# A change to a kernel

A Trainium2 kernel in raw Bass. Each change is traced through the code before it is run; then its result is given, and at the end why.

## The inputs

The reference program's inputs, by name, type and shape:

~~~text
x: float32 [8, 56, 512]
ctx_4096: float32 [8, 1500, 512]
mask_BxSxS2_ff0: float32 [8, 56, 1500]
g_xattn: float32 [1]
g_ffn: float32 [1]
L0_xattn_wq: float32 [512, 4096]
L0_xattn_wk: float32 [512, 1024]
L0_xattn_wv: float32 [512, 1024]
L0_xattn_wo: float32 [4096, 512]
L0_ffn_A: float32 [4, 16, 512]
L0_ffn_B: float32 [4, 512, 16]
L0_ffn_Wr: float32 [4, 512]
~~~

## The kernel

This version passes the check below. Parts that the changes do not touch are left out, as marked.

~~~python
from contextlib import ExitStack
import numpy as np
import concourse.bass as bass
from concourse import mybir
from concourse.alu_op_type import AluOpType as ALU
ACT = mybir.ActivationFunctionType
F32 = mybir.dt.float32
F32R = mybir.dt.float32r
AX_X = mybir.AxisListType.X
P = 128
B, SQ, D = 8, 56, 512
SK = 1500
HKV, REP, DH = 8, 4, 128
DC = D // P
HALF = DH // 2
TOK = B * SQ
ROWS = 2 * SQ
NTT = TOK // ROWS
HALVES = REP // 2
GQ = REP * SQ
GW = REP * DH
ST = 125
NT = SK // ST
SC = 500
NC = SK // SC
CT = SC // ST
PAIR = 2 * DH
VT = NT // 2
PT = NT // 2
STAGE = 3
STAGES = NT // STAGE
BANK = 512
RING = 2
PT_SLOTS = 3
EXPERTS, RANK = 4, 16
ER = EXPERTS * RANK
LORA_SCALE = 16.0 / float(np.sqrt(16.0))
EPS = 1e-5
LOWEST = -3.4e38
PASSES = ((0, 0), (1, 0), (0, 1))
V_AHEAD = 4
V_REST = VT - V_AHEAD
SCORES = HALVES * NC
K_ITEMS = HKV * NC
SV_ITEMS = HKV * SCORES + (HKV // 2) * VT
T_ITEMS = HKV * PT + NT
PE_STEP = {
# ... lines 48 to 53 left out
    "last": "S0 S1 S2 S3 S4 S5 T0 T1 T2 PV0 T3 PV1 T4 PV2 T5 PV3 PV4 PV5",
    "first": ("C0 C1 C2 V00 C3 V01 C4 K00 C5 K01 K02 C6 K03 V10 C7 V11 C8 K10 C9 K11 C10 K12 C11 K13 V20 K20 K21 "
              "K22 K23 V21 V30 V31"),
}
ACT_STEP = {
# ... lines 59 to 62 left out
    "last": "wo0 exp0 exp1 attn0 T0 T1 T2 T3 T4 T5 out",
    "first": "C0 C1 C2 C3 V0 C4 C5 C6 swap0 C7 V1 C8 C9 K0 C10 C11 swap1 Q K1 swap2 V2 K2 V3",
}
DVE_STEP = {
# ... lines 67 to 72 left out
    "last": "mask0 mask1 mask2 max0 mask3 mask4 mask5 max1 inv T0 T1 T2 T3 T4 T5 out",
    "first": "C0 C1 C2 C3 V0 C4 C5 C6 cos0 sin0 C7 V1 rot0 C8 C9 C10 C11 cos1 sin1 rot1 Q cos2 sin2 V2 rot2 V3",
}
def step_kind(g, last):
    return ("last" if last else "turn") if g == HKV - 1 else ("odd" if g % 2 else "even")
def tasks(order):
    for word in order.split():
        what = word.rstrip("0123456789")
        digits = word[len(what):]
        numbers = tuple(int(x) for x in digits) if what in ("K", "V") else (int(digits),) if digits else (0,)
        yield what, numbers
def t_fills(table, kind):
    return [(what, n) for what, (n, *_) in tasks(table[kind]) if what in ("C", "T")]
def t_place(kind, what, n):
    fills = t_fills(PE_STEP, kind)
    assert fills == t_fills(ACT_STEP, kind) == t_fills(DVE_STEP, kind)
    return fills.index((what, n))
def f32(ap):
    return ap.bitcast(F32)
def k_item(b, g, c=0):
    return b * K_ITEMS + g * NC + c
def sv_item(b, g, i=0):
    return b * SV_ITEMS + (V_AHEAD + (g // 2) * (2 * SCORES + VT) + (g % 2) * (SCORES + V_REST) + i)
def v_fill(g, m):
    return m - (0 if g % 2 else V_AHEAD)
def t_item(b, g, j, last):
    return b * T_ITEMS + (NT + g * PT + t_place(step_kind(g, last), "T", j))
def c_item(b, m):
    return b * T_ITEMS + (NT + (HKV - 1) * PT + t_place("turn", "C", m))
def wait_apart(eng, sem, value, passed):
    eng.wait_ge(sem, value)
    eng.sem_inc(passed, 1)
class Shared:
    def __init__(self, nc, ctx):
        def sb(name, shape, dt=F32):
            return ctx.enter_context(nc.sbuf_tensor(name, shape, dt))
        def sem(name):
            return ctx.enter_context(nc.semaphore(name))
        self.ident = sb("ident", [P, P])
        self.w = [[sb(f"{n}_{h}", [P, DC, HKV * DH], F32R) for h in ("hi", "lo")] for n in ("wk", "wv")]
        self.stage = sb("stage", [P, 2, STAGE * D])
        self.tables = sb("k_tables", [P, 2, SK])
        self.mask_t = sb("mask_t", [ROWS, SK])
        self.head_rows = sb("head_rows", [P, B, REP, SQ])
        self.k_work = sb("k_work", [P, max(4 * SC, REP * D)])
        self.attn = sb("attn", [P, 2, GQ])
        self.stage_loaded = [sem(f"stage_loaded{i}") for i in range(2)]
        self.tables_loaded, self.mask_loaded = sem("k_tables_loaded"), sem("mask_loaded")
        self.w_hi, self.w_lo = sem("w_hi_ready"), sem("w_lo_ready")
        self.q_stored = [sem(f"q_stored{i}") for i in range(2)]
        self.attn_stored = [sem(f"attn_stored{i}") for i in range(2)]
        self.attn_loaded = [sem(f"attn_loaded{i}") for i in range(2)]
# ... lines 125 to 127 left out
    def output_operands(self, context_halves):
        heads = dict(u=2, h=REP)
        self.attn_s = [half[:, :, :].rearrange("p c s -> p (c s)")[:, 0:2 * REP * TOK].rearrange(
            "p (u h b s) -> p u h b s", b=B, **heads) for half in context_halves]
        self.wo_s = [half[:, :, :].rearrange("p c n -> p (c n)").rearrange("p (u h n) -> p u h n", **heads)
                     for half in self.w[0]]
        self.wo_raw = [flat[:, 0:REP * D].rearrange("p (h n) -> p h n", h=REP)
                       for flat in (self.stage[:, :, :].rearrange("p u n -> p (u n)"), self.k_work[:, :])]
        self.attn_raw = [self.tables[:, :, :].rearrange("p u n -> p (u n)")[:, 0:REP * TOK].rearrange(
            "p (b h s) -> p b h s", b=B, h=REP), self.head_rows[:, :, :, :]]
def context_views(ctx_in):
    return ctx_in.rearrange("b (k t p) d -> b k p t d", k=STAGES, p=ST)
def load_context(nc, sp, shared, ctx_v, b, n):
    sp.dma_start(shared.stage[0:ST, n % 2].rearrange("p (t d) -> p t d", t=STAGE),
                 ctx_v[bass.ds(b, 1), n].rearrange("b p t d -> p (b t) d")).then_inc(shared.stage_loaded[n % 2], 16)
def load_mask(sp, shared, mask, b):
    for r in range(2):
        sp.dma_start(shared.mask_t[r * SQ:(r + 1) * SQ, :],
                     mask[bass.ds(b, 1)].rearrange("b s n -> (b s) n")).then_inc(shared.mask_loaded, 16)
def load_wo(sp, shared, wo, g, u):
    sp.dma_start(shared.wo_raw[u], wo.rearrange("(g h p) n -> g p h n", h=REP, p=P)[bass.ds(g, 1)].rearrange(
        "g p h n -> p (g h) n")).then_inc(shared.wo_loaded[u], 16)
def load_attn(sp, shared, attn_dram, g, u):
    sp.dma_start(shared.attn_raw[u].rearrange("p b h s -> p (b h s)"),
                 attn_dram[bass.ds(g, 1)].rearrange("g p b n -> p (g b n)")).then_inc(shared.attn_loaded[u], 16)
def query_part(nc, ctx, shared, x, wq, wk, wv, ctx_in, mask, q_cos, q_sin, k_cos, k_sin, q_dram):
    ident, w, stage = shared.ident, shared.w, shared.stage
    w_hi, w_lo, q_stored = shared.w_hi, shared.w_lo, shared.q_stored
    def sb(name, shape, dt=F32):
        return ctx.enter_context(nc.sbuf_tensor(name, shape, dt))
    def sem(name):
        return ctx.enter_context(nc.semaphore(name))
    x_tok = sb("q_x_tok", [ROWS, NTT, D])
    stats = sb("q_stats", [ROWS, NTT, 6])
    mv = sb("q_mv", [ROWS, NTT, 2])
    var = sb("q_var", [ROWS, NTT])
    std = sb("q_std", [ROWS, NTT])
    rstd = sb("q_rstd", [ROWS, NTT])
    xn = sb("q_xn", [ROWS, NTT, D])
    xT = [sb(f"xT_{n}", [P, DC, TOK], F32R) for n in ("hi", "lo")]
    wq_raw = sb("wq_raw", [P, 2, DC, GW])
    wq_s = [sb(f"wq_{n}", [P, 2, DC, GW], F32R) for n in ("hi", "lo")]
    cos_t = sb("q_cos_t", [P, SQ])
    sin_t = sb("q_sin_t", [P, SQ])
    q_swap = sb("q_swap", [P, 2, B, SQ])
    q_part = sb("q_part", [P, 2, B, SQ])
    q_rot = [sb("q_rot", [P, B, REP, SQ]), shared.head_rows]
    xT_banks = ctx.enter_context(nc.psum_tensor("xT_banks", [P, DC, BANK], F32))
    q_banks = ctx.enter_context(nc.psum_tensor("q_banks", [P, REP, BANK], F32))
    sp_passed = sem("q_sp_passed")
    x_loaded, tables_loaded = [sem(f"x_loaded{t}") for t in range(NTT)], sem("q_tables_loaded")
    wq_loaded = [sem(f"wq_loaded{i}") for i in range(2)]
    wq_first = [sem(f"wq_first{h}") for h in range(REP)]
    first_hi, first_lo = sem("wq_first_hi_ready"), sem("wq_first_lo_ready")
    cleared, ident_ready = sem("ident_cleared"), sem("ident_ready")
    stats_ready, mv_ready, var_ready, std_ready, rstd_ready, xn_ready = (
        sem(f"q_{n}_ready") for n in ("stats", "mv", "var", "std", "rstd", "xn"))
    xT_banked, xT_hi, xT_lo = sem("xT_banked"), sem("xT_hi_ready"), sem("xT_lo_ready")
    wq_hi, wq_lo = sem("wq_hi_ready"), sem("wq_lo_ready")
    q_ready, q_free, q_swapped, q_sined, q_rotated = (
        sem(n) for n in ("q_ready", "q_free", "q_swapped", "q_sined", "q_rotated"))
    swap_free = sem("q_swap_free")
    x_v = x.rearrange("(t b) s d -> (b s) t d", t=NTT)
    wq_v = wq.rearrange("(c p) n -> p c n", p=P)
    w_v = [m.rearrange("(c p) n -> c p n", p=P) for m in (wk, wv)]
    pairs = HKV // 2
    heads2 = 2 * REP
    block = ctx.enter_context(nc.Block())
    @block.sync
    def _(sp):
        for u in range(2):
            sp.sem_inc(q_stored[u], 16)
        for counted in (wq_hi, wq_lo):
            sp.sem_inc(counted, 1)
        sp.sem_inc(wq_loaded[0], 16)
        for t in range(NTT):
            sp.dma_start(x_tok[:, t, :], x_v[:, t]).then_inc(x_loaded[t], 16)
        for h in range(REP):
            head = slice(h * DH, (h + 1) * DH)
            sp.dma_start(wq_raw[:, 0, :, head], wq_v[:, :, head]).then_inc(wq_first[h], 16)
        sp.dma_start(cos_t[:, :], q_cos).then_inc(tables_loaded, 16)
        sp.dma_start(sin_t[:, :], q_sin).then_inc(tables_loaded, 16)
        sp.dma_start(wq_raw[:, 1], wq_v[:, :, GW:2 * GW]).then_inc(wq_loaded[1], 16)
        for n in range(2):
            sp.dma_start(stage[:, n, 0:HKV * DH], w_v[n][0]).then_inc(shared.stage_loaded[n], 16)
        def two_groups(i, last):
            for u in range(2):
                if not last:
                    sp.wait_ge(wq_hi, i * 2 + (u + 1))
                    wait_apart(sp, wq_lo, i * 2 + (u + 1), sp_passed)
                    src = wq_v[:, :, bass.ds(i * (2 * GW) + (2 + u) * GW, GW)]
                    sp.dma_start(wq_raw[:, u], src).then_inc(wq_loaded[u], 16)
                wait_apart(sp, w_lo, i * 2 + (u + 1), sp_passed)
                if not last:
                    sp.dma_start(stage[:, u, 0:HKV * DH],
                                 w_v[u][bass.ds(i + 1, 1)].rearrange("c p n -> p (c n)")).then_inc(shared.stage_loaded[u], 16)
                else:
                    load_context(nc, sp, shared, context_views(ctx_in), 0, u)
                wait_apart(sp, q_rotated, i * heads2 + (u + 1) * REP, sp_passed)
                dst = q_dram[bass.ds(i * 2 + u, 1)].rearrange("g p b n -> p (g b n)")
                sp.dma_start(dst, q_rot[u][:, :, :, :].rearrange("p b h s -> p (b h s)")).then_inc(q_stored[u], 16)
        sp.wait_ge(first_lo, REP)
        with sp.Fori(0, pairs - 1) as i:
            two_groups(i, False)
        for n, table in enumerate((k_cos, k_sin)):
            sp.dma_start(shared.tables[:, n], table).then_inc(shared.tables_loaded, 16)
        load_mask(sp, shared, mask, 0)
        two_groups(pairs - 1, True)
        sp.wait_ge(q_stored[0], 16 * (pairs + 1))
    @block.gpsimd
    def _(pool):
        nc.gpsimd.memset(ident[:, :], 0.0).then_inc(cleared, 1)
        pool.wait_ge(cleared, 1)
        nc.gpsimd.affine_select(out=ident[:, :], in_=ident[:, :], compare_op=ALU.not_equal, fill=1.0,
                                base=0, pattern=[[-1, P]], channel_multiplier=1).then_inc(ident_ready, 1)
        def wq_low(n, u):
            pool.wait_ge(wq_hi, n + 1)
            nc.gpsimd.tensor_tensor(wq_s[1][:, u], wq_raw[:, u], f32(wq_s[0][:, u]), ALU.subtract).then_inc(wq_lo, 1)
        def two_groups(i, last):
            for u in range(2):
                if not (last and u == 1):
                    wq_low(i * 2 + (u + 1), 1 - u)
                pool.wait_ge(w_hi, i * 2 + (u + 1))
                nc.gpsimd.tensor_tensor(w[u][1][:, bass.ds(i, 1), :], stage[:, u:u + 1, 0:HKV * DH],
                                        f32(w[u][0][:, bass.ds(i, 1), :]), ALU.subtract).then_inc(w_lo, 1)
        for h in range(REP):
            head = slice(h * DH, (h + 1) * DH)
            pool.wait_ge(first_hi, h + 1)
            nc.gpsimd.tensor_tensor(wq_s[1][:, 0, :, head], wq_raw[:, 0, :, head], f32(wq_s[0][:, 0, :, head]),
                                    ALU.subtract).then_inc(first_lo, 1)
        with pool.Fori(0, pairs - 1) as i:
            two_groups(i, False)
        two_groups(pairs - 1, True)
    @block.scalar
    def _(act):
        act.wait_ge(var_ready, 1)
        nc.scalar.activation(std[:, :], var[:, :], ACT.Sqrt).then_inc(std_ready, 1)
        def split_wq(n, u):
            act.wait_ge(wq_loaded[u], (n - u) * 8 + 16)
            nc.scalar.activation(wq_s[0][:, u], wq_raw[:, u], ACT.Copy).then_inc(wq_hi, 1)
        for c in range(DC):
            head = slice(c * DH, (c + 1) * DH)
            act.wait_ge(wq_first[c], 16)
            nc.scalar.activation(wq_s[0][:, 0, :, head], wq_raw[:, 0, :, head], ACT.Copy).then_inc(first_hi, 1)
            act.wait_ge(xT_banked, c + 1)
            nc.scalar.activation(xT[0][:, c, :], xT_banks[:, c, 0:TOK], ACT.Copy).then_inc(xT_hi, 1)
        def two_groups(i, last):
            for u in range(2):
                if not (last and u == 1):
                    split_wq(i * 2 + (u + 1), 1 - u)
                for hh in range(REP):
                    act.wait_ge(q_ready, i * heads2 + (u * REP + hh + 1))
                    act.wait_ge(swap_free, i * heads2 + (u * REP + hh + 1))
                    for lo in range(2):
                        nc.scalar.activation(
                            q_swap[lo * HALF:(lo + 1) * HALF, hh % 2].rearrange("p b s -> p (b s)"),
                            q_banks[(1 - lo) * HALF:(2 - lo) * HALF, hh, 0:TOK], ACT.Copy).then_inc(q_swapped, 1)
                    if hh == (0 if last and u == 1 else 2):
                        act.wait_ge(shared.stage_loaded[u], i * 16 + 16)
                        nc.scalar.activation(w[u][0][:, bass.ds(i, 1), :], stage[:, u:u + 1, 0:HKV * DH],
                                             ACT.Copy).then_inc(w_hi, 1)
        with act.Fori(0, pairs - 1) as i:
            two_groups(i, False)
        two_groups(pairs - 1, True)
    @block.tensor
    def _(pe):
        pe.wait_ge(ident_ready, 1)
        for c in range(DC):
            for t in range(NTT):
                if c == 0:
                    pe.wait_ge(xn_ready, t + 1)
                mm = nc.tensor.transpose(xT_banks[:, c, t * ROWS:(t + 1) * ROWS], xn[:, t, c * P:(c + 1) * P],
                                         ident[0:ROWS, 0:ROWS])
            mm.then_inc(xT_banked, 1)
        def two_groups(i):
            for u in range(2):
                pe.wait_ge(wq_lo, i * 2 + (u + 1))
                for hh in range(REP):
                    pe.wait_ge(q_free, i * heads2 + (u * REP + hh + 1))
                    if u == 0:
                        pe.wait_ge(first_lo, hh + 1)
                    for c in range(DC):
                        if u == 0 and hh == 0:
                            pe.wait_ge(xT_lo, c + 1)
                        for n, (a, m) in enumerate(PASSES):
                            mm = nc.tensor.matmul(q_banks[:, hh, 0:TOK], wq_s[a][:, u, c, hh * DH:(hh + 1) * DH],
                                                  xT[m][:, c, :], start=(c == 0 and n == 0),
                                                  stop=(c == DC - 1 and n == len(PASSES) - 1))
                    mm.then_inc(q_ready, 1)
        with pe.Fori(0, pairs) as i:
            two_groups(i)
    @block.vector
    def _(dve):
        dve.sem_inc(q_free, REP)
        dve.sem_inc(swap_free, 2)
        for t in range(NTT):
            dve.wait_ge(x_loaded[t], 16)
            nc.vector.bn_stats(stats[:, t], x_tok[:, t]).then_inc(stats_ready, 1)
        for t in range(NTT):
            dve.wait_ge(stats_ready, t + 1)
            nc.vector.bn_aggr(mv[:, t], stats[:, t]).then_inc(mv_ready, 1)
        dve.wait_ge(mv_ready, NTT)
        nc.vector.tensor_scalar(var[:, :], mv[:, :, 1], EPS, None, ALU.add).then_inc(var_ready, 1)
        dve.wait_ge(std_ready, 1)
        nc.vector.reciprocal(rstd[:, :], std[:, :]).then_inc(rstd_ready, 1)
        dve.wait_ge(rstd_ready, 1)
        for t in range(NTT):
            nc.vector.tensor_scalar(xn[:, t], x_tok[:, t], mv[:, t, 0:1], rstd[:, t:t + 1],
                                    ALU.subtract, ALU.mult).then_inc(xn_ready, 1)
        for c in range(DC):
            dve.wait_ge(xT_hi, c + 1)
            nc.vector.tensor_tensor(xT[1][:, c, :], xT_banks[:, c, 0:TOK], f32(xT[0][:, c, :]),
                                    ALU.subtract).then_inc(xT_lo, 1)
        dve.wait_ge(tables_loaded, 32)
        cos_b = cos_t[:, None, :].broadcast_to([P, B, SQ])
        sin_b = sin_t[:, None, :].broadcast_to([P, B, SQ])
        def two_groups(i):
            for u in range(2):
                dve.wait_ge(q_stored[u], i * 16 + 16)
                for hh in range(REP):
                    n = u * REP + hh
                    s = hh % 2
                    dve.wait_ge(q_swapped, i * (2 * heads2) + 2 * (n + 1))
                    nc.vector.tensor_tensor(q_part[:, s], q_banks[:, hh, 0:TOK].rearrange("p (b s) -> p b s", b=B),
                                            cos_b, ALU.mult).then_inc(q_free, 1)
                    nc.vector.tensor_tensor(q_swap[:, s], q_swap[:, s], sin_b, ALU.mult).then_inc(q_sined, 1)
                    dve.wait_ge(q_free, i * heads2 + (REP + n + 1))
                    dve.wait_ge(q_sined, i * heads2 + (n + 1))
                    nc.vector.tensor_tensor(q_rot[u][:, :, hh, :], q_part[:, s], q_swap[:, s],
                                            ALU.add).then_inc(q_rotated, 1)
                    dve.wait_ge(q_rotated, i * heads2 + (n + 1))
                    dve.sem_inc(swap_free, 1)
        with dve.Fori(0, pairs) as i:
            two_groups(i)
def attention_part(nc, ctx, shared, cT, ctx_in, mask, wo, q_dram, inv_dram, attn_dram):
    ident, stage, w, tables, mask_t = shared.ident, shared.stage, shared.w, shared.tables, shared.mask_t
    stage_loaded, attn, attn_stored = shared.stage_loaded, shared.attn, shared.attn_stored
    def sb(name, shape, dt=F32):
        return ctx.enter_context(nc.sbuf_tensor(name, shape, dt))
    def ps(name, n):
        return ctx.enter_context(nc.psum_tensor(name, [P, n, BANK], F32))
    def sem(name):
        return ctx.enter_context(nc.semaphore(name))
    def halves(name, shape):
        return [sb(f"{name}_{h}", shape, F32R) for h in ("hi", "lo")]
    v = halves("v", [ST, NT, PAIR])
    k = halves("k", [P, SK])
    k_swap, k_rot = (shared.k_work[:, n * 2 * SC:(n + 1) * 2 * SC].rearrange("p (s n) -> p s n", s=2) for n in range(2))
    prob = [sb(f"prob{h}", [ROWS, SK]) for h in range(HALVES)]
    pT = sb("pT", [ST, PT_SLOTS, 2, 2, GQ], F32R)
    q_raw = sb("q_raw", [P, 2, GQ])
    q = halves("q", [P, GQ])
    chunk_max = sb("chunk_max", [ROWS, HALVES, NC])
    neg_max = sb("neg_max", [ROWS, HALVES])
    row_sum = sb("row_sum", [ROWS, HALVES])
    inv_sum = sb("inv_sum", [ROWS, HALVES])
    inv_b = sb("inv_b", [P, GQ])
    o_lo = sb("o_lo", [P, GQ])
    o_sum = sb("o_sum", [P, GQ])
    k_banks, sv_banks, t_banks, o_banks = ps("k_banks", RING), ps("sv_banks", RING), ps("t_banks", RING), ps("o_banks", RING)
    q_loaded = [sem(f"q_loaded{i}") for i in range(2)]
    sp_passed, dve_passed = sem("sp_passed"), sem("dve_passed")
    sv_ready, sv_free, v_hi = sem("sv_ready"), sem("sv_free"), sem("v_hi_ready")
    k_ready, k_swapped, k_free, k_sined, k_rotated, k_hi, k_lo = (
        sem(n) for n in ("k_ready", "k_swapped", "k_free", "k_sined", "k_rotated", "k_hi_ready", "k_lo_ready"))
    t_ready, t_hi, t_free = sem("t_ready"), sem("t_hi_ready"), sem("t_free")
    o_ready, o_lo_copied, o_free, attn_ready = sem("o_ready"), sem("o_lo_copied"), sem("o_free"), sem("attn_ready")
    inv_stored, inv_loaded = sem("inv_stored"), sem("inv_loaded")
    max_ready, p_ready, inv_ready = sem("max_ready"), sem("p_ready"), sem("inv_ready")
    q_hi, q_lo = sem("q_hi_ready"), sem("q_lo_ready")
    w_loads = DC
    c_loads = STAGES // 2
    ctx_v = context_views(ctx_in)
    steps2 = HKV // 2
    def c_stage_ready(eng, b, m):
        n = m // STAGE
        eng.wait_ge(stage_loaded[n % 2], b * (16 * c_loads) + 16 * (w_loads + n // 2 + 1))
    def c_tile(m):
        return stage[0:ST, (m // STAGE) % 2, (m % STAGE) * D:(m % STAGE + 1) * D]
    block = ctx.enter_context(nc.Block())
    @block.sync
    def _(sp):
        def load_q(b, g):
            sp.dma_start(q_raw[:, g % 2], q_dram[g, :, bass.ds(b, 1)].rearrange("p b n -> p (b n)")).then_inc(q_loaded[g % 2], 16)
        for s in range(2):
            sp.sem_inc(attn_stored[s], 16)
        load_q(0, 0)
        sp.wait_ge(shared.q_stored[1], 16 * (HKV // 2 + 1))
        load_q(0, 1)
        for n in range(2, STAGES):
            sp.wait_ge(t_ready, (n - 1) * STAGE)
            load_context(nc, sp, shared, ctx_v, 0, n)
        def batch(b, last):
            if not last:
                for n in range(2):
                    wait_apart(sp, t_ready, t_item(b, 0, 0, last) + 1, sp_passed)
                    load_context(nc, sp, shared, ctx_v, b + 1, n)
            for g in range(HKV):
                if g == HKV - 1 and not last:
                    for n in range(2, STAGES):
                        wait_apart(sp, t_ready, c_item(b, (n - 1) * STAGE - 1) + 1, sp_passed)
                        load_context(nc, sp, shared, ctx_v, b + 1, n)
                    wait_apart(sp, sv_free, RING + sv_item(b, g, SCORES), sp_passed)
                    load_mask(sp, shared, mask, b + 1)
                if g == HKV - 1 and last:
                    sp.wait_ge(k_lo, k_item(b, g, NC - 1) + 1)
                    sp.wait_ge(sv_ready, sv_item(b, g - 1, SCORES + v_fill(g - 1, VT - 1)) + 1)
                    for u in range(2):
                        sp.wait_ge(attn_stored[u], 16 * (b * steps2 + 2))
                        load_attn(sp, shared, attn_dram, u, u)
                        if u == 0:
                            load_wo(sp, shared, wo, 1, 1)
                wait_apart(sp, inv_ready, b * (HKV * HALVES) + (g + 1) * HALVES, sp_passed)
                with nc.allow_non_contiguous_dma("224 numbers"):
                    sp.dma_start(inv_dram[g].rearrange("h r -> r h"), inv_sum[:, :]).then_inc(inv_stored, 16)
                wait_apart(sp, inv_stored, b * (16 * HKV) + 16 * (g + 1), sp_passed)
                sp.dma_start(inv_b[:, :], inv_dram[g:g + 1].rearrange("g h r -> g (h r)").broadcast_to([P, GQ])).then_inc(inv_loaded, 16)
                if g + 2 < HKV or not last:
                    wait_apart(sp, q_lo, b * HKV + (g + 1), sp_passed)
                    load_q(b + (g + 2) // HKV, (g + 2) % HKV)
                if g == 1 and last:
                    load_wo(sp, shared, wo, 0, 0)
                wait_apart(sp, attn_ready, b * HKV + (g + 1), sp_passed)
                sp.dma_start(attn_dram[g, :, bass.ds(b, 1)].rearrange("p b n -> p (b n)"), attn[:, g % 2]).then_inc(attn_stored[g % 2], 16)
        with sp.Fori(0, B - 1) as b:
            batch(b, False)
        batch(B - 1, True)
    @block.gpsimd
    def _(pool):
        def k_low(item, s, c):
            pool.wait_ge(k_hi, item + 1)
            nc.gpsimd.tensor_tensor(k[1][:, c * SC:(c + 1) * SC], k_rot[:, s], f32(k[0][:, c * SC:(c + 1) * SC]),
                                    ALU.subtract).then_inc(k_lo, 1)
        for c in range(NC):
            k_low(k_item(0, 0, c), c % 2, c)
        def batch(b, last):
            for g in range(1, HKV + 1 - last):
                for c in range(NC):
                    k_low(k_item(b, g, c), (g * NC + c) % 2, c)
        with pool.Fori(0, B - 1) as b:
            batch(b, False)
        batch(B - 1, True)
        wo_low(nc, pool, nc.gpsimd, shared, 0, 0)
        attn_low(nc, pool, nc.gpsimd, shared, 0, 0)
    @block.scalar
    def _(act):
        def k_exchange(item, s):
            act.wait_ge(k_ready, item + 1)
            if not isinstance(item, int) or item >= 2:
                act.wait_ge(k_rotated, item - 1)
            for lo in range(2):
                nc.scalar.activation(k_swap[lo * HALF:(lo + 1) * HALF, s],
                                     k_banks[(1 - lo) * HALF:(2 - lo) * HALF, s, 0:SC], ACT.Copy).then_inc(k_swapped, 1)
        def k_high(item, s, c):
            act.wait_ge(k_rotated, item + 1)
            nc.scalar.activation(k[0][:, c * SC:(c + 1) * SC], k_rot[:, s], ACT.Copy).then_inc(k_hi, 1)
        def c_high(item, s, m):
            act.wait_ge(t_ready, item + 1)
            nc.scalar.activation(cT[0][:, :, m * ST:(m + 1) * ST],
                                 t_banks[:, s, 0:DC * ST].rearrange("p (c s) -> p c s", c=DC), ACT.Copy).then_inc(t_hi, 1)
        def q_high(b, g):
            n = g % 2
            act.wait_ge(q_loaded[n], b * (16 * steps2) + 16 * (g // 2 + 1))
            nc.scalar.activation(q[0][:, :], q_raw[:, n], ACT.Copy).then_inc(q_hi, 1)
        def v_high(item, m):
            act.wait_ge(sv_ready, item + 1)
            nc.scalar.activation(v[0][:, 2 * m:2 * m + 2, :],
                                 sv_banks[0:ST, m % 2, :].rearrange("p (t n) -> p t n", t=2), ACT.Copy).then_inc(v_hi, 1)
        for what, (n, *_) in tasks(ACT_STEP["first"]):
            if what == "Q":
# ... lines 498 to 506 left out
        def step(b, g, last):
            kn = k_item(b, g + 1)
            kind = step_kind(g, last)
            for what, (n, *_) in tasks(ACT_STEP[kind]):
# ... lines 511 to 523 left out
                if what == "out":
                    act.wait_ge(o_ready, b * HKV + (g + 1))
                    nc.scalar.activation(o_lo[:, :], o_banks[:, g % 2, GQ:2 * GQ], ACT.Copy).then_inc(o_lo_copied, 1)
                if what == "wo":
                    wo_high(nc, act, shared, n, n)
# ... lines 529 to 534 left out
                if what == "T":
                    act.wait_ge(t_ready, t_item(b, g, n, last) + 1)
                    nc.scalar.activation(pT[:, n % PT_SLOTS, :, 0, :],
                                         t_banks[0:ST, t_bank, 0:2 * GQ].rearrange("p (t n) -> p t n", t=2),
                                         ACT.Copy).then_inc(t_hi, 1)
        with act.Fori(0, B - 1) as b:
            for g in range(HKV):
# ... lines 542 to 546 left out
        def k_part(item, s, g, c, d, context_item):
            if d == 0:
                pe.wait_ge(k_free, item + 1)
                if context_item is not None:
                    pe.wait_ge(t_free, context_item + (RING + 1))
            for n, (a, m) in enumerate(PASSES):
                mm = nc.tensor.matmul(k_banks[:, s, 0:SC], w[0][a][:, d, g * DH:(g + 1) * DH],
                                      cT[m][:, d, c * SC:(c + 1) * SC], start=(d == 0 and n == 0),
                                      stop=(d == DC - 1 and n == len(PASSES) - 1))
            if d == DC - 1:
                mm.then_inc(k_ready, 1)
# ... lines 558 to 570 left out
        def c_transposes(b, item, s, m):
            pe.wait_ge(t_free, item + 1)
            if m % STAGE == 0:
                c_stage_ready(pe, b, m)
            for d in range(DC):
                mm = nc.tensor.transpose(t_banks[:, s, d * ST:(d + 1) * ST], c_tile(m)[:, d * P:(d + 1) * P],
                                         ident[0:ST, 0:ST])
            mm.then_inc(t_ready, 1)
        def scores(b, g, i):
            h, c = divmod(i, NC)
            if i == 0:
                pe.wait_ge(q_lo, b * HKV + (g + 1))
            pe.wait_ge(sv_free, sv_item(b, g, i) + 1)
            if h == 0:
                pe.wait_ge(k_lo, k_item(b, g, c) + 1)
            for n, (a, m) in enumerate(PASSES):
                mm = nc.tensor.matmul(sv_banks[0:ROWS, i % 2, 0:SC], q[a][:, h * ROWS:(h + 1) * ROWS],
                                      k[m][:, c * SC:(c + 1) * SC], start=(n == 0), stop=(n == len(PASSES) - 1))
            mm.then_inc(sv_ready, 1)
        def transposes(b, g, s, j, last):
            pe.wait_ge(t_free, t_item(b, g, j, last) + 1)
            if j == 0:
                pe.wait_ge(p_ready, b * (HKV * HALVES) + (g + 1) * HALVES)
            for t in range(2):
                for h in range(HALVES):
                    col = t * GQ + h * ROWS
                    mm = nc.tensor.transpose(t_banks[0:ST, s, col:col + ROWS],
                                             prob[h][:, (2 * j + t) * ST:(2 * j + t + 1) * ST], ident[0:ROWS, 0:ROWS])
            mm.then_inc(t_ready, 1)
# ... lines 600 to 647 left out
    def _(dve):
        for ring in (k_free, sv_free, t_free, o_free):
            dve.sem_inc(ring, RING)
        def k_cos_part(item, s, c):
            dve.wait_ge(k_swapped, item * 2 + 2)
            if not isinstance(item, int) or item >= 2:
                dve.wait_ge(k_lo, item - 1)
            nc.vector.tensor_tensor(k_rot[:, s], k_banks[:, s, 0:SC], tables[:, 0, c * SC:(c + 1) * SC],
                                    ALU.mult).then_inc(k_free, 1)
        def k_sin_part(s, c):
            nc.vector.tensor_tensor(k_swap[:, s], k_swap[:, s], tables[:, 1, c * SC:(c + 1) * SC],
                                    ALU.mult).then_inc(k_sined, 1)
        def k_rotate(item, s):
            dve.wait_ge(k_free, item + (RING + 1))
            dve.wait_ge(k_sined, item + 1)
            nc.vector.tensor_tensor(k_rot[:, s], k_rot[:, s], k_swap[:, s], ALU.add).then_inc(k_rotated, 1)
        def c_low(item, s, m):
            dve.wait_ge(t_hi, item + 1)
            dst = slice(m * ST, (m + 1) * ST)
            nc.vector.tensor_tensor(cT[1][:, :, dst], t_banks[:, s, 0:DC * ST].rearrange("p (c s) -> p c s", c=DC),
                                    f32(cT[0][:, :, dst]), ALU.subtract).then_inc(t_free, 1)
        def q_low(b, g):
            dve.wait_ge(q_hi, b * HKV + (g + 1))
            nc.vector.tensor_tensor(q[1][:, :], q_raw[:, g % 2], f32(q[0][:, :]), ALU.subtract).then_inc(q_lo, 1)
        def v_low(item, m):
            dve.wait_ge(v_hi, item + 1)
            nc.vector.tensor_tensor(v[1][:, 2 * m:2 * m + 2, :], sv_banks[0:ST, m % 2, :].rearrange("p (t n) -> p t n", t=2),
                                    f32(v[0][:, 2 * m:2 * m + 2, :]), ALU.subtract).then_inc(sv_free, 1)
# ... lines 676 to 689 left out
        def step(b, g, last):
# ... lines 691 to 694 left out
            for what, (n, *_) in tasks(DVE_STEP[kind]):
# ... lines 696 to 704 left out
                if what == "max":
                    dve.wait_ge(sv_free, sv_item(b, g, (n + 1) * NC) + RING)
                    nc.vector.tensor_reduce(neg_max[:, n:n + 1], chunk_max[:, n, :], AX_X, ALU.max,
                                            negate=True).then_inc(max_ready, 1)
                if what == "inv":
                    for h in range(HALVES):
# ... lines 711 to 729 left out
                if what == "out":
                    dve.wait_ge(o_lo_copied, b * HKV + (g + 1))
                    nc.vector.tensor_tensor(o_sum[:, :], o_banks[:, g % 2, 0:GQ], o_lo[:, :], ALU.add).then_inc(o_free, 1)
                    dve.wait_ge(o_free, b * HKV + (RING + g + 1))
                    dve.wait_ge(inv_loaded, b * (16 * HKV) + 16 * (g + 1))
                    dve.wait_ge(attn_stored[g % 2], b * (16 * steps2) + 16 * (g // 2 + 1))
                    nc.vector.tensor_tensor(attn[:, g % 2], o_sum[:, :], inv_b[:, :], ALU.mult).then_inc(attn_ready, 1)
        with dve.Fori(0, B - 1) as b:
            for g in range(HKV):
# ... lines 739 to 741 left out
def attn_high(nc, act, shared, n, u):
    act.wait_ge(shared.attn_loaded[u], (n - u) * 8 + 16)
    nc.scalar.activation(shared.attn_s[0][:, u].rearrange("p h b s -> p b h s"), shared.attn_raw[u],
                         ACT.Copy).then_inc(shared.attn_hi, 1)
def wo_high(nc, act, shared, n, u):
    act.wait_ge(shared.wo_loaded[u], (n - u) * 8 + 16)
    nc.scalar.activation(shared.wo_s[0][:, u], shared.wo_raw[u], ACT.Copy).then_inc(shared.wo_hi, 1)
def attn_low(nc, eng, ops, shared, n, u):
    eng.wait_ge(shared.attn_hi, n + 1)
    ops.tensor_tensor(shared.attn_s[1][:, u].rearrange("p h b s -> p b h s"), shared.attn_raw[u],
                      f32(shared.attn_s[0][:, u]).rearrange("p h b s -> p b h s"), ALU.subtract).then_inc(shared.attn_lo, 1)
def wo_low(nc, eng, ops, shared, n, u):
    eng.wait_ge(shared.wo_hi, n + 1)
    ops.tensor_tensor(shared.wo_s[1][:, u], shared.wo_raw[u], f32(shared.wo_s[0][:, u]),
                      ALU.subtract).then_inc(shared.wo_lo, 1)
def output_part(nc, ctx, shared, x, wo, a_in, b_in, wr, g_xattn, g_ffn, attn_dram, out):
    def sb(name, shape, dt=F32):
        return ctx.enter_context(nc.sbuf_tensor(name, shape, dt))
    def sem(name):
        return ctx.enter_context(nc.semaphore(name))
# ... lines 762 to 791 left out
    acc = ctx.enter_context(nc.psum_tensor("acc", [P, NTT, BANK], F32))
    yT_banks = ctx.enter_context(nc.psum_tensor("yT_banks", [P, NTT, BANK], F32))
    sp_passed = sem("o_sp_passed")
# ... lines 795 to 802 left out
        sem(n) for n in ("midT_banked", "midT_ready", "delta_ready", "res_ready", "stored"))
    x_v = x.rearrange("(t b) s d -> (b s) t d", t=NTT)
    out_v = out.rearrange("(t b) s d -> (b s) t d", t=NTT)
    pairs = HKV // 2
    SMALL = 16 * (4 + DC)
    block = ctx.enter_context(nc.Block())
    @block.sync
    def _(sp):
        def two_groups(i):
            for u in range(2):
                sp.wait_ge(shared.attn_lo, i * 2 + (u + 1))
                wait_apart(sp, shared.wo_lo, i * 2 + (u + 1), sp_passed)
                load_wo(sp, shared, wo, i * 2 + (2 + u), u)
                load_attn(sp, shared, attn_dram, i * 2 + (2 + u), u)
        for u in range(2):
            sp.wait_ge(shared.attn_stored[u], 16 * (B * (HKV // 2) + 1))
        two_groups(0)
        sp.dma_start(x_tok[:, :, :], x_v).then_inc(x_loaded, 16)
        with nc.allow_non_contiguous_dma("small operands"):
            sp.dma_start(ar[0:ER, :], a_in.rearrange("e r f -> (e r) f")).then_inc(small_loaded, 16)
            sp.dma_start(ar[ER:ER + EXPERTS, :], wr).then_inc(small_loaded, 16)
            for n, gate in enumerate((g_xattn, g_ffn)):
                sp.dma_start(gate_raw[:, n:n + 1], gate.rearrange("(a n) -> a n", a=1).broadcast_to([ROWS, 1])).then_inc(small_loaded, 16)
            for c in range(DC):
                sp.dma_start(b_raw[:, c], b_in[:, c * P:(c + 1) * P, :].rearrange("e o r -> o e r")).then_inc(small_loaded, 16)
        with sp.Fori(1, pairs - 1) as i:
            two_groups(i)
        for t in range(NTT):
            sp.wait_ge(res_ready, t + 1)
            sp.dma_start(out_v[:, t], res[:, t]).then_inc(stored, 16)
        sp.wait_ge(stored, 16 * NTT)
    @block.gpsimd
    def _(pool):
        nc.gpsimd.memset(earlier[:, :, :, :], 1.0).then_inc(earlier_steps, 1)
        pool.wait_ge(earlier_steps, 1)
        nc.gpsimd.affine_select(out=earlier[:, :, :, :], in_=earlier[:, :, :, :], compare_op=ALU.is_gt, fill=0.0, base=0,
                                pattern=[[0, NTT], [1, EXPERTS], [-1, EXPERTS]], channel_multiplier=0).then_inc(earlier_steps, 1)
    @block.scalar
    def _(act):
        def y_transposed(t):
            act.wait_ge(yT_banked, t + 1)
            nc.scalar.activation(yT[:, t], yT_banks[:, t, 0:DC * ROWS].rearrange("p (c n) -> p c n", c=DC),
                                 ACT.Copy).then_inc(yT_ready, 1)
        wo_high(nc, act, shared, 1, 1)
        attn_high(nc, act, shared, 1, 1)
        with act.Fori(1, pairs) as i:
            for u in range(2):
                act.wait_ge(group_done, i * 2 + (u - 1))
                wo_high(nc, act, shared, i * 2 + u, u)
                attn_high(nc, act, shared, i * 2 + u, u)
        act.wait_ge(small_loaded, SMALL)
        nc.scalar.activation(tanh_g[:, :], gate_raw[:, :], ACT.Tanh).then_inc(tanh_ready, 1)
        def y_std(t):
            act.wait_ge(var_ready, t + 1)
            nc.scalar.activation(std[:, t:t + 1], var[:, t:t + 1], ACT.Sqrt).then_inc(std_ready, 1)
        for t in range(NTT - 1):
            y_std(t)
        y_transposed(0)
        y_transposed(1)
        y_std(NTT - 1)
        y_transposed(2)
        y_transposed(3)
        act.wait_ge(gate_steps, 4)
        nc.scalar.activation(exps[:, :, :], shifted[:, :, :], ACT.Exp).then_inc(exp_ready, 1)
    @block.tensor
    def _(pe):
        def project(t, h, u, first, last):
            for n, (a, m) in enumerate(PASSES):
                mm = nc.tensor.matmul(acc[0:ROWS, t, :],
                                      attn_s[a][:, u, h].rearrange("p b s -> p (b s)")[:, t * ROWS:(t + 1) * ROWS],
                                      wo_s[m][:, u, h, :], start=(first and n == 0),
                                      stop=(last and n == len(PASSES) - 1), skip_group_check=True)
            return mm
        def group(g, u, first=False):
            pe.wait_ge(shared.attn_lo, g + 1)
            pe.wait_ge(shared.wo_lo, g + 1)
            for h in range(REP):
                for t in range(NTT):
                    mm = project(t, h, u, first and h == 0, False)
            mm.then_inc(group_done, 1)
        group(0, 0, True)
        group(1, 1)
        with pe.Fori(1, pairs - 1) as i:
            for u in range(2):
                group(i * 2 + u, u)
        pe.wait_ge(small_loaded, SMALL)
        n = ER + EXPERTS
        for c in range(DC):
            mm = nc.tensor.transpose(yT_banks[:, 0, c * n:(c + 1) * n], ar[:, c * P:(c + 1) * P], ident[0:n, 0:n])
        mm.then_inc(small_banked, 1)
        for c in range(DC):
            mm = nc.tensor.transpose(yT_banks[0:ER, 1, c * P:(c + 1) * P], b_raw[:, c].rearrange("p e r -> p (e r)"), ident[:, :])
        mm.then_inc(small_banked, 1)
        group(HKV - 2, 0)
        pe.wait_ge(shared.attn_lo, HKV)
        pe.wait_ge(shared.wo_lo, HKV)
        for t in range(NTT):
            for h in range(REP):
                mm = project(t, h, 1, False, h == REP - 1)
            mm.then_inc(acc_done, 1)
        pe.wait_ge(small_copied, 2)
        def transpose_y(t):
            pe.wait_ge(yn_ready, t + 1)
            for c in range(DC):
                mm = nc.tensor.transpose(yT_banks[:, t, c * ROWS:(c + 1) * ROWS], yn[:, t, c * P:(c + 1) * P], ident[0:ROWS, 0:ROWS])
            mm.then_inc(yT_banked, 1)
        def mid_and_logits(t):
            pe.wait_ge(yT_ready, t + 1)
            for c in range(DC):
                mm = nc.tensor.matmul(acc[0:ROWS, 0, t * n:(t + 1) * n], yT[:, t, c], arT[:, c, :],
                                      start=(c == 0), stop=(c == DC - 1))
            mm.then_inc(z_banked, 1)
        for t in range(NTT):
            transpose_y(t)
            if t > 0:
                mid_and_logits(t - 1)
        mid_and_logits(NTT - 1)
        pe.wait_ge(mid_ready, 1)
        for t in range(NTT):
            mm = nc.tensor.transpose(yT_banks[0:ER, 0, t * ROWS:(t + 1) * ROWS], mid[:, t].rearrange("p e r -> p (e r)"), ident[0:ROWS, 0:ROWS])
        mm.then_inc(midT_banked, 1)
        pe.wait_ge(midT_ready, 1)
        for t in range(NTT):
            nc.tensor.matmul(acc[0:ROWS, t, :], midT[:, t * ROWS:(t + 1) * ROWS], bT[:, :], start=True, stop=True).then_inc(delta_ready, 1)
    @block.vector
    def _(dve):
        def split_group(n, u):
            wo_low(nc, dve, nc.vector, shared, n, u)
            attn_low(nc, dve, nc.vector, shared, n, u)
# ... lines 932 to 941 left out
        for t in range(NTT):
            dve.wait_ge(acc_done, t + 1)
            nc.vector.scalar_tensor_tensor(out=y[:, t], in0=acc[0:ROWS, t, :], scalar=tanh_g[:, 0:1], in1=x_tok[:, t],
                                           op0=ALU.mult, op1=ALU.add).then_inc(y_ready, 1)
            dve.wait_ge(y_ready, t + 1)
            nc.vector.bn_stats(stats[:, t], y[:, t]).then_inc(stats_ready, 1)
            dve.wait_ge(stats_ready, t + 1)
            nc.vector.bn_aggr(mv[:, t], stats[:, t]).then_inc(mv_ready, 1)
            dve.wait_ge(mv_ready, t + 1)
            nc.vector.tensor_scalar(var[:, t:t + 1], mv[:, t, 1:2], EPS, None, ALU.add).then_inc(var_ready, 1)
            dve.wait_ge(std_ready, t + 1)
            nc.vector.reciprocal(rstd[:, t:t + 1], std[:, t:t + 1]).then_inc(rstd_ready, 1)
            dve.wait_ge(rstd_ready, t + 1)
            nc.vector.tensor_scalar(yn[:, t], y[:, t], mv[:, t, 0:1], rstd[:, t:t + 1], ALU.subtract, ALU.mult).then_inc(yn_ready, 1)
        dve.wait_ge(z_banked, NTT)
        nc.vector.tensor_copy(z[:, :, :], acc[0:ROWS, 0, 0:NTT * (ER + EXPERTS)].rearrange("p (t n) -> p t n", t=NTT)).then_inc(z_ready, 1)
# ... lines 958 to 967 left out
        dve.wait_ge(earlier_steps, 2)
        nc.vector.tensor_tensor(ties[:, :, :, :], ties[:, :, :, :], earlier[:, :, :, :], ALU.mult).then_inc(gate_steps, 1)
        dve.wait_ge(gate_steps, 5)
        nc.vector.tensor_tensor(beats[:, :, :, :], beats[:, :, :, :], ties[:, :, :, :], ALU.add).then_inc(gate_steps, 1)
        dve.wait_ge(gate_steps, 6)
        nc.vector.tensor_reduce(rank[:, :, :], beats[:, :, :, :], AX_X, ALU.add).then_inc(gate_steps, 1)
        dve.wait_ge(gate_steps, 7)
        dve.wait_ge(exp_ready, 1)
        nc.vector.scalar_tensor_tensor(out=gates[:, :, :], in0=rank[:, :, :], scalar=2.0, in1=exps[:, :, :],
                                       op0=ALU.is_lt, op1=ALU.mult).then_inc(gate_steps, 1)
        dve.wait_ge(gate_steps, 8)
        nc.vector.tensor_reduce(total[:, :], gates[:, :, :], AX_X, ALU.add).then_inc(gate_steps, 1)
        dve.wait_ge(gate_steps, 9)
        nc.vector.reciprocal(inv_total[:, :], total[:, :]).then_inc(gate_steps, 1)
        dve.wait_ge(gate_steps, 10)
        nc.vector.scalar_tensor_tensor(out=gates[:, :, :], in0=gates[:, :, :], scalar=LORA_SCALE,
                                       in1=inv_total[:, :, None].broadcast_to([ROWS, NTT, EXPERTS]),
                                       op0=ALU.mult, op1=ALU.mult).then_inc(gate_steps, 1)
        dve.wait_ge(gate_steps, 11)
        nc.vector.tensor_tensor(mid[:, :, :, :], z[:, :, 0:ER].rearrange("p t (e r) -> p t e r", e=EXPERTS),
                                gates[:, :, :, None].broadcast_to([ROWS, NTT, EXPERTS, RANK]), ALU.mult).then_inc(mid_ready, 1)
        dve.wait_ge(midT_banked, 1)
        nc.vector.tensor_copy(midT[:, :], yT_banks[0:ER, 0, 0:TOK]).then_inc(midT_ready, 1)
        for t in range(NTT):
            dve.wait_ge(delta_ready, t + 1)
            nc.vector.scalar_tensor_tensor(out=res[:, t], in0=acc[0:ROWS, t, :], scalar=tanh_g[:, 1:2], in1=y[:, t],
                                           op0=ALU.mult, op1=ALU.add).then_inc(res_ready, 1)
def flamingo_block(nc, x, ctx_in, mask, g_xattn, g_ffn, wq, wk, wv, wo, a_in, b_in, wr,
                   q_cos, q_sin, k_cos, k_sin, out):
    q_dram = nc.dram_tensor("q_by_head", (HKV, P, B, GQ), F32).ap()
    attn_dram = nc.dram_tensor("attn_by_head", (HKV, P, B, GQ), F32).ap()
    inv_dram = nc.dram_tensor("inv_by_head", (HKV, HALVES, ROWS), F32).ap()
    with ExitStack() as whole:
        shared = Shared(nc, whole)
        with ExitStack() as ctx:
            query_part(nc, ctx, shared, x, wq, wk, wv, ctx_in, mask, q_cos, q_sin, k_cos, k_sin, q_dram)
        cT = [whole.enter_context(nc.sbuf_tensor(f"cT_{h}", [P, DC, SK], F32R)) for h in ("hi", "lo")]
# ... lines 1005 to 1009 left out
def rotary_tables(positions, scale):
    inv_freq = (1.0 / np.float32(10000.0) ** (np.arange(0, DH, 2, dtype=np.float32) / np.float32(DH))).astype(np.float32)
    ang = (inv_freq[:, None] * np.arange(positions, dtype=np.float32)[None, :]).astype(np.float32)
    cos, sin = np.cos(ang).astype(np.float32), np.sin(ang).astype(np.float32)
    return (np.concatenate([cos, cos]) * np.float32(scale)).astype(np.float32), \
        (np.concatenate([-sin, sin]) * np.float32(scale)).astype(np.float32)
_INS = ['x', 'ctx_4096', 'mask_BxSxS2_ff0', 'g_xattn', 'g_ffn', 'L0_xattn_wq', 'L0_xattn_wk', 'L0_xattn_wv',
        'L0_xattn_wo', 'L0_ffn_A', 'L0_ffn_B', 'L0_ffn_Wr']
_OUTS = [((B, SQ, D), 'float32')]
def kernel(**inputs):
# ... lines 1020 to 1028 left out
    for name, a in given.items():
        arrays[f"in_{name}_dram"] = a
        args.append(nc.dram_tensor(f"in_{name}_dram", a.shape, _mybir.dt.from_np(a.dtype), kind="ExternalInput").ap())
    for i, (shape, dtype) in enumerate(_OUTS):
        dt = _mybir.dt.from_np(_np.dtype(dtype))
        args.append(nc.dram_tensor(f"out_{i}_dram", shape, dt, kind="ExternalOutput").ap())
# ... lines 1035 to 1039 left out
~~~

## The check

Each version is built for the chip and then run in the instruction-level simulator with its race detector on. The run must end, and the outputs must be finite and agree with the reference within bounds. A version can fail by a data race, a semaphore race, a deadlock, NaN or inf, wrong values, a read of memory that it has not written, or a refusal by the build. The simulator fills memory that was never written with NaN and refuses most reads of bytes that still belong to an earlier tile. The race detector takes semaphore waits and drains, with what follows from them, as order. Queue order serves between TensorE's matmuls and transposes, except in the row-tile case below; on another engine it does not order a compute instruction's write after an earlier compute instruction's read, whatever the distance. It also counts as data races, when nothing orders them, two engines on one PSUM bank and 32-partition quadrant, reads included; two matmuls from different row tiles of one tiling mode into one bank and quadrant; and two Pool instructions in which different Q7 cores both read or both write the same 16 partitions, the cores being counted from each operand's start partition. A wait on an engine's compute instruction covers its earlier compute instructions. Most reads of SBUF or PSUM bytes last written under another tensor's name are refused, padding included.

## Change 1, to the kernel above

~~~diff
--- before.py
+++ after.py
@@ -169,8 +169,7 @@
     wq_s = [sb(f"wq_{n}", [P, 2, DC, GW], F32R) for n in ("hi", "lo")]
     cos_t = sb("q_cos_t", [P, SQ])
     sin_t = sb("q_sin_t", [P, SQ])
-    q_swap = sb("q_swap", [P, 2, B, SQ])
-    q_part = sb("q_part", [P, 2, B, SQ])
+    q_sine = sb("q_sine", [P, 2, B, SQ])
     q_rot = [sb("q_rot", [P, B, REP, SQ]), shared.head_rows]
     xT_banks = ctx.enter_context(nc.psum_tensor("xT_banks", [P, DC, BANK], F32))
     q_banks = ctx.enter_context(nc.psum_tensor("q_banks", [P, REP, BANK], F32))
@@ -184,9 +183,8 @@
         sem(f"q_{n}_ready") for n in ("stats", "mv", "var", "std", "rstd", "xn"))
     xT_banked, xT_hi, xT_lo = sem("xT_banked"), sem("xT_hi_ready"), sem("xT_lo_ready")
     wq_hi, wq_lo = sem("wq_hi_ready"), sem("wq_lo_ready")
-    q_ready, q_free, q_swapped, q_sined, q_rotated = (
-        sem(n) for n in ("q_ready", "q_free", "q_swapped", "q_sined", "q_rotated"))
-    swap_free = sem("q_swap_free")
+    q_ready, q_free, q_swapped, q_sined, q_cosined, q_rotated = (
+        sem(n) for n in ("q_ready", "q_free", "q_swapped", "q_sined", "q_cosined", "q_rotated"))
     x_v = x.rearrange("(t b) s d -> (b s) t d", t=NTT)
     wq_v = wq.rearrange("(c p) n -> p c n", p=P)
     w_v = [m.rearrange("(c p) n -> c p n", p=P) for m in (wk, wv)]
@@ -217,15 +215,12 @@
                     wait_apart(sp, wq_lo, i * 2 + (u + 1), sp_passed)
                     src = wq_v[:, :, bass.ds(i * (2 * GW) + (2 + u) * GW, GW)]
                     sp.dma_start(wq_raw[:, u], src).then_inc(wq_loaded[u], 16)
-                wait_apart(sp, w_lo, i * 2 + (u + 1), sp_passed)
+                sp.wait_ge(w_lo, i * 2 + (u + 1))
                 if not last:
                     sp.dma_start(stage[:, u, 0:HKV * DH],
                                  w_v[u][bass.ds(i + 1, 1)].rearrange("c p n -> p (c n)")).then_inc(shared.stage_loaded[u], 16)
                 else:
                     load_context(nc, sp, shared, context_views(ctx_in), 0, u)
-                wait_apart(sp, q_rotated, i * heads2 + (u + 1) * REP, sp_passed)
-                dst = q_dram[bass.ds(i * 2 + u, 1)].rearrange("g p b n -> p (g b n)")
-                sp.dma_start(dst, q_rot[u][:, :, :, :].rearrange("p b h s -> p (b h s)")).then_inc(q_stored[u], 16)
         sp.wait_ge(first_lo, REP)
         with sp.Fori(0, pairs - 1) as i:
             two_groups(i, False)
@@ -271,24 +266,30 @@
             nc.scalar.activation(wq_s[0][:, 0, :, head], wq_raw[:, 0, :, head], ACT.Copy).then_inc(first_hi, 1)
             act.wait_ge(xT_banked, c + 1)
             nc.scalar.activation(xT[0][:, c, :], xT_banks[:, c, 0:TOK], ACT.Copy).then_inc(xT_hi, 1)
-        def two_groups(i, last):
+        def two_groups(i, first, last):
             for u in range(2):
                 if not (last and u == 1):
                     split_wq(i * 2 + (u + 1), 1 - u)
+                act.wait_ge(shared.stage_loaded[u], i * 16 + 16)
+                nc.scalar.activation(w[u][0][:, bass.ds(i, 1), :], stage[:, u:u + 1, 0:HKV * DH],
+                                     ACT.Copy).then_inc(w_hi, 1)
                 for hh in range(REP):
                     act.wait_ge(q_ready, i * heads2 + (u * REP + hh + 1))
-                    act.wait_ge(swap_free, i * heads2 + (u * REP + hh + 1))
+                    act.wait_ge(q_sined, i * heads2 + (u * REP + hh + 1))
                     for lo in range(2):
-                        nc.scalar.activation(
-                            q_swap[lo * HALF:(lo + 1) * HALF, hh % 2].rearrange("p b s -> p (b s)"),
-                            q_banks[(1 - lo) * HALF:(2 - lo) * HALF, hh, 0:TOK], ACT.Copy).then_inc(q_swapped, 1)
-                    if hh == (0 if last and u == 1 else 2):
-                        act.wait_ge(shared.stage_loaded[u], i * 16 + 16)
-                        nc.scalar.activation(w[u][0][:, bass.ds(i, 1), :], stage[:, u:u + 1, 0:HKV * DH],
-                                             ACT.Copy).then_inc(w_hi, 1)
-        with act.Fori(0, pairs - 1) as i:
-            two_groups(i, False)
-        two_groups(pairs - 1, True)
+                        nc.scalar.activation(xT_banks[lo * HALF:(lo + 1) * HALF, hh, 0:TOK],
+                                             q_banks[(1 - lo) * HALF:(2 - lo) * HALF, hh, 0:TOK], ACT.Copy).then_inc(q_swapped, 1)
+                    if hh == 1 and not (first and u == 0):
+                        store_group(i * 2 + (u - 1), 1 - u)
+        def store_group(n, u):
+            act.wait_ge(q_rotated, (n + 1) * REP)
+            act.dma_start(q_dram[bass.ds(n, 1)].rearrange("g p b n -> p (g b n)"),
+                          q_rot[u][:, :, :, :].rearrange("p b h s -> p (b h s)")).then_inc(q_stored[u], 16)
+        two_groups(0, True, False)
+        with act.Fori(1, pairs - 1) as i:
+            two_groups(i, False, False)
+        two_groups(pairs - 1, False, True)
+        store_group(HKV - 1, 1)
     @block.tensor
     def _(pe):
         pe.wait_ge(ident_ready, 1)
@@ -319,7 +320,7 @@
     @block.vector
     def _(dve):
         dve.sem_inc(q_free, REP)
-        dve.sem_inc(swap_free, 2)
+        dve.sem_inc(q_sined, REP)
         for t in range(NTT):
             dve.wait_ge(x_loaded[t], 16)
             nc.vector.bn_stats(stats[:, t], x_tok[:, t]).then_inc(stats_ready, 1)
@@ -347,16 +348,16 @@
                 for hh in range(REP):
                     n = u * REP + hh
                     s = hh % 2
+                    bank = q_banks[:, hh, 0:TOK].rearrange("p (b s) -> p b s", b=B)
                     dve.wait_ge(q_swapped, i * (2 * heads2) + 2 * (n + 1))
-                    nc.vector.tensor_tensor(q_part[:, s], q_banks[:, hh, 0:TOK].rearrange("p (b s) -> p b s", b=B),
-                                            cos_b, ALU.mult).then_inc(q_free, 1)
-                    nc.vector.tensor_tensor(q_swap[:, s], q_swap[:, s], sin_b, ALU.mult).then_inc(q_sined, 1)
-                    dve.wait_ge(q_free, i * heads2 + (REP + n + 1))
-                    dve.wait_ge(q_sined, i * heads2 + (n + 1))
-                    nc.vector.tensor_tensor(q_rot[u][:, :, hh, :], q_part[:, s], q_swap[:, s],
-                                            ALU.add).then_inc(q_rotated, 1)
+                    nc.vector.tensor_tensor(q_sine[:, s], xT_banks[:, hh, 0:TOK].rearrange("p (b s) -> p b s", b=B),
+                                            sin_b, ALU.mult).then_inc(q_sined, 1)
+                    nc.vector.tensor_tensor(bank, bank, cos_b, ALU.mult).then_inc(q_cosined, 1)
+                    dve.wait_ge(q_sined, i * heads2 + (REP + n + 1))
+                    dve.wait_ge(q_cosined, i * heads2 + (n + 1))
+                    nc.vector.tensor_tensor(q_rot[u][:, :, hh, :], bank, q_sine[:, s], ALU.add).then_inc(q_rotated, 1)
                     dve.wait_ge(q_rotated, i * heads2 + (n + 1))
-                    dve.sem_inc(swap_free, 1)
+                    dve.sem_inc(q_free, 1)
         with dve.Fori(0, pairs) as i:
             two_groups(i)
 def attention_part(nc, ctx, shared, cT, ctx_in, mask, wo, q_dram, inv_dram, attn_dram):
~~~

### Trace

**1. The diff, hunk by hunk.**
- SBUF: `q_swap` and `q_part` go and `q_sine` [P, 2, B, SQ] comes, so the space shrinks.
- Semaphores: `swap_free` goes and `q_cosined` comes.
- SP: the wait on `w_lo` loses its separate `sem_inc`; the wait on `q_rotated` and the store of `q_rot` leave.
- ACT: `two_groups` gains `first`. The `w_hi` split moves ahead of the head loop. Swaps now go to `xT_banks[.., hh, 0:TOK]`. The new `store_group` issues the `q_rot` DMA. Group pair 0 is peeled.
- DVE setup: `q_sined` starts at REP = 4.
- DVE loop: sine reads `xT_banks`, cosine works in place in `q_banks`, the add reads both products, and `q_free` becomes a `sem_inc` after the `q_rotated` wait.

**2. Names and operands.** `q_sine` has 2 slots of 448 fp32. It is written by the sine before the add reads it. Each DVE `tensor_tensor` has one PSUM tensor input: `xT_banks` with `sin_b`, `bank` with `cos_b`, `bank` with `q_sine`. The Trainium skill's PSUM page allows VectorE at most one PSUM tensor input and requires 4-byte output; all are fp32. ACT reads and writes PSUM in fp32, with 64 partitions from start 0 or 64. `bank` [P, 8, 56] is a contiguous 448 of 512 columns. `xT_banks` and `q_banks` hold 4 banks each. No printed line of this block still uses a removed name.

**3. Can a swap overwrite transposed x still being read?** Item 0 writes bank 0 after `q_ready` >= 1. PE increments that only after c = 3, having met `pe.wait_ge(xT_lo, c + 1)` up to 4. Each `xT_lo` follows the DVE read of its bank, which follows `xT_hi`, the ACT read. PE's own transposes preceded `xT_banked`. So all four banks are quiet before the first swap, ACT's own earlier reads included, without leaning on ACT queue order.

**4. Reuse of `xT_banks`.** Number the items N = 8i + 4u + hh. ACT waits for `q_sined` >= N + 1.
- N = 0 to 3: met by the initial 4.
- N = 4: needs 5, which is the sine of item 0, the same bank.
- N = 31: needs 32 = 4 + 28, the sine of item 27.

That is exactly the last reader of the bank. The DVE wait `i * heads2 + (REP + n + 1)` is 5 for item 0 and 36 for item 31, its own sine. The offset agrees.

**5. Reuse of `q_banks`.** PE waits for `q_free` >= N + 1. Initially 4; item 0 adds the fifth after `dve.wait_ge(q_rotated, i * heads2 + (n + 1))`. Item 4 therefore starts after item 0's add. That add followed `q_cosined` >= 1, and the DVE work followed `q_swapped` >= 2, both ACT reads. PE is clear of every reader and of the in-place write. Its `start=True` on the first matmul overwrites the leftover product.

**6. Is cosine in place a hazard with ACT, or a collision?** Cosine of item N begins at `q_swapped` >= 2(N + 1), after both half reads. ACT may then be at N + 1 to N + 3, all in other banks; N + 4 needs PE to refill the bank, hence the add. Sine likewise touches `xT_banks[hh]` while ACT writes a different hh, or waits on `q_sined`. No two engines share a bank and quadrant.

**7. DVE read-after-write and slots.** The add waits for both `q_sined` and `q_cosined`, so neither product is read stale. The `q_sine` slot hh % 2 is rewritten two items later, by which time `q_rotated` for the earlier add has been waited for.

**8. Store of `q_rot`.** `store_group(n, u)` waits for `q_rotated` >= 4(n + 1).
- i = 0, u = 0: skipped.
- i = 0, u = 1, hh = 1: group 0, value 4.
- i = 1, u = 0: group 1, slot 1, value 8.
- i = 3, u = 1: group 6, value 28.
- After the loop: group 7, value 32.

Groups 0 to 7 are each stored once. `q_stored[0]` ends at 16 + 4·16 = 80, the value SP waits for; `q_stored[1]` also reaches 80, the value `16 * (HKV // 2 + 1)` in attention. The DMA page permits plain DMAs from ACT.

**9. Semaphore race on `q_stored`?** SP gives the initial 16 and ACT's DMA the rest. The first ACT store follows rotations for which DVE had waited for 16, so SP's increment comes first. The next store on the same semaphore follows DVE's wait for the previous total: group 2 waits for 32. The warning on two DMAs in flight sharing one semaphore does not bite.

**10. Can the stores deadlock?** DVE group 2 needs store 0, which ACT issues in group 1 after swap item 5. Item 5 needs `q_sined` >= 6, item 1's sine, and `q_ready` 6; neither needs store 0. `q_rotated` 4 needs only group 0 swaps, already issued. In general DVE group m needs store m − 2, issued during ACT group m − 1, which waits only for rotation of group m − 2. That closes.

**11. The moved weight split.** At ACT group m, `stage_loaded[u]` was loaded by SP at step m − 2 after `w_lo` >= m − 1. Pool reaches that using `wq_hi` and `w_hi` from the start of ACT group m − 2. Groups 0 and 1 have initial loads. For group 7 the wait is 64 = initial plus three loads. In group 1, `split_wq(2, 0)` waits for `wq_loaded[0]` >= 32: 16 plus SP's i = 0 load, gated by `first_lo` and initial counts. No cycle.

**12. SP running farther ahead.** Does the removed `q_rotated` wait protect anything else? `wq_raw` loads still follow `wq_hi` and `wq_lo`; stage and context loads follow `w_lo`, after ACT's and Pool's reads. ACT overwrites `wq_s[0][:, 1 - u]` only after all four `q_ready` of the previous group; Pool follows ACT. The bare `sp.wait_ge(w_lo, ...)` still stands before the DMA in SP order; the separate increment orders nothing the DMA needs.

**13. Ends of lifetimes.** `q_rot[0]` is freed only after SP saw 80. `q_rot[1]` is `head_rows`, shared, and printed `attn_raw` reuse comes far later, behind `q_stored[1]`. The callers in `flamingo_block` are partly left out; nothing in them is needed for these counts.

**14. Weighing.** No fault was found. The riskiest access is ACT's write into `xT_banks[hh]`, closed at first by `pe.wait_ge(xT_lo, c + 1)` through `q_ready` and later by `q_sined` >= N + 1. Next is the in-place cosine, closed by `q_swapped` and the late `q_free`. The arithmetic is the same q·cos + swapped·sin. The forecast is a pass; what remains uncertain is builder treatment of the bare wait and the ACT DMA.

Verdict before the run: it passes the check (chance of passing: 88 in 100).

### Result

The version passed the check. It also gave the right result on a Trainium2 chip.

## Why change 1 passed

A near version failed with a data race:

~~~text
RaceCondition: Single-core race (core 0)
WRITE(wq_hi) without proper synchronization with prior op READ(wq_hi) which is PE instruction #19, but this WRITE is only synchronized with PE instructions through #16.
Prior Instruction I-314 :  PE Matmult out=[dt.float32@q_banks_set:[[2048, 128], [1, 448]]] in=[dt.float32r@xT_lo_set:[[1792, 128], [1, 448]], dt.float32r@wq_hi_set:[[4096, 128], [1, 128]]] start_tensor_calc=False stop_tensor_calc=False tile_size=(128, 128) tile_position=(0, 0) 
[cut]
~~~

From that version to this one (the hunks that bear on the fault; 5 others are left out):

~~~diff
--- before.py
+++ after.py
@@ -276,7 +274,21 @@
                 nc.scalar.activation(w[u][0][:, bass.ds(i, 1), :], stage[:, u:u + 1, 0:HKV * DH],
                                      ACT.Copy).then_inc(w_hi, 1)
-        with act.Fori(0, pairs - 1) as i:
-            two_groups(i, False)
-        two_groups(pairs - 1, True)
+                for hh in range(REP):
+                    act.wait_ge(q_ready, i * heads2 + (u * REP + hh + 1))
+                    act.wait_ge(q_sined, i * heads2 + (u * REP + hh + 1))
+                    for lo in range(2):
+                        nc.scalar.activation(xT_banks[lo * HALF:(lo + 1) * HALF, hh, 0:TOK],
+                                             q_banks[(1 - lo) * HALF:(2 - lo) * HALF, hh, 0:TOK], ACT.Copy).then_inc(q_swapped, 1)
+                    if hh == 1 and not (first and u == 0):
+                        store_group(i * 2 + (u - 1), 1 - u)
+        def store_group(n, u):
+            act.wait_ge(q_rotated, (n + 1) * REP)
+            act.dma_start(q_dram[bass.ds(n, 1)].rearrange("g p b n -> p (g b n)"),
+                          q_rot[u][:, :, :, :].rearrange("p b h s -> p (b h s)")).then_inc(q_stored[u], 16)
+        two_groups(0, True, False)
+        with act.Fori(1, pairs - 1) as i:
+            two_groups(i, False, False)
+        two_groups(pairs - 1, False, True)
+        store_group(HKV - 1, 1)
     @block.tensor
     def _(pe):
@@ -337,12 +350,10 @@
                     s = hh % 2
                     bank = q_banks[:, hh, 0:TOK].rearrange("p (b s) -> p b s", b=B)
-                    dve.wait_ge(q_ready, i * heads2 + (n + 1))
-                    for lo in range(2):
-                        rows = slice(lo * HALF, (lo + 1) * HALF)
-                        nc.vector.tensor_tensor(q_sine[rows, s], bank[(1 - lo) * HALF:(2 - lo) * HALF], sin_b[rows],
-                                                ALU.mult).then_inc(q_turned, 1)
-                    dve.wait_ge(q_turned, i * (3 * heads2) + (3 * n + 2))
-                    nc.vector.tensor_tensor(bank, bank, cos_b, ALU.mult).then_inc(q_turned, 1)
-                    dve.wait_ge(q_turned, i * (3 * heads2) + (3 * n + 3))
+                    dve.wait_ge(q_swapped, i * (2 * heads2) + 2 * (n + 1))
+                    nc.vector.tensor_tensor(q_sine[:, s], xT_banks[:, hh, 0:TOK].rearrange("p (b s) -> p b s", b=B),
+                                            sin_b, ALU.mult).then_inc(q_sined, 1)
+                    nc.vector.tensor_tensor(bank, bank, cos_b, ALU.mult).then_inc(q_cosined, 1)
+                    dve.wait_ge(q_sined, i * heads2 + (REP + n + 1))
+                    dve.wait_ge(q_cosined, i * heads2 + (n + 1))
                     nc.vector.tensor_tensor(q_rot[u][:, :, hh, :], bank, q_sine[:, s], ALU.add).then_inc(q_rotated, 1)
                     dve.wait_ge(q_rotated, i * heads2 + (n + 1))
~~~

The weak spot is the reuse of `wq_s[0]`, named `wq_hi` in the message. `split_wq(i * 2 + (u + 1), 1 - u)` overwrites the slot whose weights the previous group multiplied. Its own `act.wait_ge(wq_loaded[u], ...)` proves that new raw weights arrived, not that PE has read the old ones. SP requests the load for `split_wq(2, 0)` after `first_lo` and initial counts, with no PE matmul in that chain. What protects the slot is `act.wait_ge(q_ready, i * heads2 + (u * REP + hh + 1))`: by group 1, ACT has passed `q_ready` 4, so PE has read all of slot 0.

In the near version ACT had no head loop, and only DVE waited on `q_ready`. PE's transposes number 4 × 4 = 16, so "through #16" is exactly what `xT_banked` gives ACT. PE #19 is the third matmul, pass `(0, 1)`, which reads `wq_hi` and `xT_lo` as printed. The overwriting instruction is cut from the message; likely it is `split_wq(2, 0)`. The new ACT loop restores the order.

The rule comes from the message and the check: a write needs semaphore order after another engine's read. The Trainium skill's overview likewise says engines synchronise only through semaphores. Before change 1 the same `q_ready` wait in ACT's swap loop protected the slot. The near version on a chip: not run.

The trace in hindsight. The forecast was right. Step 12 decided it: ACT overwrites the slot "only after all four `q_ready` of the previous group", the very order that the near version lacked. Step 14 ranked the write into `xT_banks[hh]` as riskiest and did not name this place. Recounted and holding: `q_sined` 5, 32 and 36, store waits 4, 8, 28 and 32, `q_stored` 80, `stage_loaded` 64, `wq_loaded` 32. The run settles the doubts left in step 14, the bare `w_lo` wait and the DMA issued from ACT. Step 13 touched the partly left-out `flamingo_block` but rested no count on it.

To carry over. When a change moves work that waited on matmul completion from one engine to another, check whether the engine that overwrites the matmul's weight slot still meets a wait on those matmuls; a wait on the arrival of new raw data does not cover the old reads when there is no such matmul in the chain of waits behind the load.
